# A change to a kernel

A Trainium2 kernel in raw Bass. Each change is traced through the code before it is run; then its result is given, and at the end why.

## The inputs

From the reference program:

~~~python
kernel_name = 'mk_flamingo_gated_d1_seqx_r4_2de49d'
~~~

The reference program's inputs, by name, type and shape:

~~~text
x: float32 [2, 1024, 256]
ctx_768: float32 [2, 64, 192]
mask_1x1xSxS2_bk0: bool [1, 1, 1024, 64]
g_xattn: float32 [1]
g_ffn: float32 [1]
L0_xattn_ln_gamma: float32 [256]
L0_xattn_ln_beta: float32 [256]
L0_xattn_Wq: float32 [256, 1024]
L0_xattn_Wkv: float32 [192, 2048]
L0_xattn_Wo: float32 [1024, 256]
L0_xattn_bo: float32 [256]
L0_ffn_gate_w: float32 [16, 256]
L0_ffn_w1: float32 [16, 256, 512]
L0_ffn_w2: float32 [16, 512, 256]
~~~

## The kernel

This version passes the check below. Parts that the changes do not touch are left out, as marked.

~~~python
from contextlib import ExitStack
import concourse.bass as bass
from concourse import mybir
F32 = mybir.dt.float32
F32R = mybir.dt.float32r
BF16 = mybir.dt.bfloat16
F16 = mybir.dt.float16
U32 = mybir.dt.uint32
I32 = mybir.dt.int32
U8 = mybir.dt.uint8
ALU = mybir.AluOpType
ACT = mybir.ActivationFunctionType
AX = mybir.AxisListType
P = 128
BATCH, SEQ, DIM = 2, 1024, 256
TOKENS = BATCH * SEQ
TILES = TOKENS // P
LAST = TILES - 1
DEEP = 3
PER_BATCH = SEQ // P
DC = DIM // P
KEYS, CTX = 64, 192
HEADS, HDIM = 16, 64
INNER = HEADS * HDIM
HC = INNER // P
HK = HEADS * KEYS
HALF = HK // 2
EXPERTS, FF = 16, 512
FC = FF // P
CAPACITY = int(1.25 * TOKENS * 2 / EXPERTS)
SLOT_TILES = -(-CAPACITY // P)
SLOTS = [min(P, CAPACITY - P * j) for j in range(SLOT_TILES)]
# ... lines 33 to 40 left out
class Count:
    def __init__(self, engine, sem):
        self.engine, self.sem, self.k = engine, sem, 0
    def done(self, instruction):
        self.k += 1
        instruction.then_inc(self.sem, 1)
        self.engine.wait_ge(self.sem, self.k)
    def mark(self, instruction):
        self.k += 1
        instruction.then_inc(self.sem, 1)
    def sync(self):
        wait(self.engine, self.sem, self.k)
def exists(t, n=TILES):
    return 0 <= t < n
def wait(engine, sem, value):
    if value > 0:
        engine.wait_ge(sem, value)
def build(nc, x, ctx_in, mask, g_xattn, g_ffn, ln_gamma, ln_beta, wq, wkv, wo, bo, gate_w, w1, w2, out):
# ... lines 59 to 63 left out
    w1_load = w1.rearrange("e (c p) f -> e p c f", p=P)
    w2_load = w2.rearrange("e (c p) d -> e p c d", p=P)
    with ExitStack() as held:
        def sb(name, shape, dt=F32):
            return held.enter_context(nc.sbuf_tensor(name, shape, dt))
        def pb(name, shape, dt=F32):
            return held.enter_context(nc.psum_tensor(name, shape, dt))
        def sem(name):
            return held.enter_context(nc.semaphore(name))
# ... lines 73 to 76 left out
        wo_sb = sb("wo_sb", [P, HC, DIM])
        ctxT = sb("ctxT", [P, 2, P])
        wqT = sb("wqT", [P, HC, DIM])
        diag = sb("diag", [P, 2 * HC * BATCH * P])
        k_diag, v_diag = (diag[:, k * HC * BATCH * P:(k + 1) * HC * BATCH * P].rearrange("p (c b m) -> p c b m", c=HC, b=BATCH)
                          for k in range(2))
        score_t = sb("score_t", [P, 2 * DC * BATCH * HK], F32R)
        value_t = sb("value_t", [P, 2 * BATCH * HC * DIM], F32R)
        n = DC * BATCH * HK
        score_w = [score_t[:, k * n:(k + 1) * n].rearrange("p (c b k) -> p c b k", c=DC, b=BATCH) for k in range(2)]
        value_w = [value_t[:, k * n:(k + 1) * n].rearrange("p (b c d) -> p b c d", b=BATCH, c=HC) for k in range(2)]
        ident = sb("ident", [P, P])
        ident_b = sb("ident_b", [P, P], BF16)
        before = sb("before", [P, P], BF16)
        ones_b = sb("ones_b", [P, P], BF16)
        iota_f = sb("iota_f", [P, EXPERTS])
        token = sb("token", [P, TILES], I32)
# ... lines 94 to 100 stand in the diff
        bo_row = sb("bo_row", [1, DIM])
        head0 = sb("head0", [1, P])
        gate_in = sb("gate_in", [EXPERTS + 2 * DC, DIM])
        gate_mean = sb("gate_mean", [EXPERTS, 2])
# ... lines 105 to 112 left out
        x_all = sb("x_all", [P, TILES, DIM])
        stats1 = sb("stats1", [P, TILES, 6])
        mv1 = sb("mv1", [P, TILES, 2])
        ln_a = sb("ln_a", [P, TILES])
        ln_b = sb("ln_b", [P, TILES])
        ln_c = sb("ln_c", [P, TILES])
        ln_d = sb("ln_d", [P, TILES])
        ln_r = sb("ln_r", [P, TILES])
        ln_nb = sb("ln_nb", [P, TILES])
# ... lines 122 to 157 left out
        raw1 = sb("raw1", [P, 2, DC, FF])
# ... lines 159 to 163 left out
        def w1_hl(p, k):
            return score_t[:, (4 * p + k) * 1024:(4 * p + k + 1) * 1024].rearrange("p (c f) -> p c f", c=DC)
# ... lines 166 to 172 left out
        def h_high_of(p):
            return h_both(p)[:, :, 0:CAPACITY]
        def h_low_of(p):
            return h_both(p)[:, :, CAPACITY + SLOTS[2]:]
        def h_third(p):
            return h_both(p)[:, :, 2 * P:2 * P + 2 * SLOTS[2]]
        def x_hl(p, k):
            n, at = DC * CAPACITY, 4 * FC * CAPACITY
            return value_t[:, at + (2 * p + k) * n:at + (2 * p + k + 1) * n].rearrange("p (c s) -> p c s", c=DC)
        ps_scores = pb("ps_scores", [P, 4, 512])
# ... lines 183 to 185 left out
        ps_x1T = ps_scores[:, 3, 0:DIM]
# ... lines 187 to 191 left out
        ps_logits = ps_scores[:, 2, 0:32].rearrange("p (a e) -> p a e", a=2)
        def count_bank(r):
            bank = ps_scores[:, 0, 0:32] if r >= LATE_PAIR else ps_scores[:, 2, 32:64]
            return bank.rearrange("p (a e) -> p a e", a=2)
        def h_at(t, h):
            if t == 0:
                return h_first[:, 2 * h:2 * h + 2]
            return ps_scores[:, 2 * h:2 * h + 2, 0:CAPACITY]
        def y_tile(e, k):
            if e == EXPERTS - 1:
                return ps_scores[:, k, 0:DIM]
            return ps_misc[:, 0:DIM] if k == 1 else ps_out[:, k // 2 * DIM:(k // 2 + 1) * DIM]
        ld_ctx, ld_wv, ld_wo = (sem(f"ld_{n}") for n in ("ctx", "wv", "wo"))
        ld_wk = [sem(f"ld_wk{n}") for n in range(2)]
        ld_wq = [sem(f"ld_wq{n}") for n in range(2)]
# ... lines 207 to 213 stand in the diff
        z1_ready, z1_turned, xn_ready, xn_split = sem("z1_ready"), sem("z1_turned"), sem("xn_ready"), sem("xn_split")
        scored, centred, low_ready, exped0, exped1 = (sem(n) for n in ("scored", "centred", "low_ready", "exped0", "exped1"))
        norm_ready, normed = sem("norm_ready"), sem("normed")
        turned, p_high, p_low, attended = sem("turned"), sem("p_high"), sem("p_low"), sem("attended")
        x1_ready, stats2_ready, ln2_ready = (sem(n) for n in ("x1_ready", "stats2_ready", "ln2_ready"))
        z2_ready, x1_turned, x1T_ready, logits, gated = (sem(n) for n in ("z2_ready", "x1_turned", "x1T_ready", "logits", "gated"))
        gated_read, shifted = sem("gated_read"), sem("shifted")
        x1_stored = [sem(f"x1_stored{k}") for k in range(2)]
        chosen_ready, counted, counts_read, slots_ready = (sem(n) for n in ("chosen_ready", "counted", "counts_read", "slots_ready"))
        spare_stored, empty_ready, empty_stored = sem("spare_stored"), sem("empty_ready"), sem("empty_stored")
        dispatched = [sem(f"dispatched{k}") for k in range(2)]
        dve_done, routing_done, pool_done = sem("dve_done"), sem("routing_done"), sem("pool_done")
        w1_loaded = [sem(f"w1_loaded{k}") for k in range(2)]
        w2_loaded = [sem(f"w2_loaded{k}") for k in range(2)]
        w1_high, w1_low, w2_high, w2_low = (sem(n) for n in ("w1_high", "w1_low", "w2_high", "w2_low"))
        fetched = [sem(f"fetched{k}") for k in range(GATHERS)]
        added = [sem(f"added{k}") for k in range(2)]
        xg_turned, x_high, x_low = sem("xg_turned"), sem("x_high"), sem("x_low")
        h_made, h_act, h_high, h_low = sem("h_made"), sem("h_act"), sem("h_high"), sem("h_low")
        y_made, y_ready, y_lowered, y_last = sem("y_made"), sem("y_ready"), sem("y_lowered"), sem("y_last")
        JOBS = [("ctx", 0)] + [("kr", n) for n in range(2)]
        JOBS += [("kt", 0), ("gate", 0), ("kt", 1)] + [("q", n) for n in range(HC // 2)]
        JOBS += [("score", n) for n in range(4)] + [("vr", n) for n in range(2)]
        N_FIRST = len(JOBS)
        JOBS += [("score", n) for n in range(4, 6)] + [("vt", n) for n in range(2)] + [("score", n) for n in range(6, HC)]
        N_KEYS = len(JOBS)
        JOBS += [("value", n) for n in range(HC)]
        N_JOBS = len(JOBS)
        JOB_OF = {job: n for n, job in enumerate(JOBS)}
        BANKS = [ps_scores[:, n] for n in range(4)], [ps_pT[:, 0], ps_pT[:, 1], ps_out[:, :], ps_scores[:, 3]]
# ... lines 244 to 246 left out
        NORMS = ((0, X_FIRST), (X_FIRST, TILES // 2), (TILES // 2, TILES - 4), (TILES - 4, TILES))
# ... lines 248 to 250 left out
        PAIRS = TILES // 2
# ... lines 252 to 255 left out
        def steps(step, job=None, jobs_after=None, end=TILES):
            jobs_after = jobs_after or JOBS_AFTER
            for s in range(-2, end):
                step(s, s % 2, s // 2)
                if job:
                    for n in jobs_after.get(s, ()):
# ... lines 262 to 267 stand in the diff
        @block.sync
        def _(sp):
            sp.dma_start(ctx_sb[:, :], ctx_in.rearrange("b m c -> (b m) c")).then_inc(ld_ctx, 16)
            for h in range(2):
                half = slice(h * INNER // 2, (h + 1) * INNER // 2)
                sp.dma_start(wkv_a[:, half], wkv[0:P, half]).then_inc(ld_wk[h], 16)
                sp.dma_start(wkv_b[:, half], wkv[P:CTX, half]).then_inc(ld_wk[h], 16)
            for h in range(2):
                half = slice(h * INNER // 2, (h + 1) * INNER // 2)
                sp.dma_start(wq_sb[:, :, half], wq[:, half].rearrange("(c p) n -> p c n", p=P)).then_inc(ld_wq[h], 16)
            sp.dma_start(wkv_a[:, INNER:], wkv[0:P, INNER:]).then_inc(ld_wv, 16)
            sp.dma_start(wkv_b[:, INNER:], wkv[P:CTX, INNER:]).then_inc(ld_wv, 16)
            sp.dma_start(x_all[:, 0:X_FIRST], x_load[:, 0:X_FIRST]).then_inc(ld_x[0], 16)
            sp.dma_start(x_all[:, X_FIRST:TILES // 2], x_load[:, X_FIRST:TILES // 2]).then_inc(ld_x[1], 16)
            sp.dma_start(mask8[:, :, :], mask_load).then_inc(ld_mask, 16)
            sp.dma_start(gates[:, 0:1], g_xattn.rearrange("(a n) -> a n", a=1).to_broadcast([P, 1])).then_inc(ld_small, 16)
            sp.dma_start(gates[:, 1:2], g_ffn.rearrange("(a n) -> a n", a=1).to_broadcast([P, 1])).then_inc(ld_small, 16)
            sp.dma_start(bo_row[:, :], bo.rearrange("(a n) -> a n", a=1)).then_inc(ld_small, 16)
            sp.dma_start(wo_sb[:, :, :], wo.rearrange("(c p) n -> p c n", p=P)).then_inc(ld_wo, 16)
            sp.dma_start(x_all[:, TILES // 2:], x_load[:, TILES // 2:]).then_inc(ld_x[2], 16)
            sp.wait_ge(idle_ready, 1)
            sp.dma_start(out[TOKENS:TOKENS + DUMMY, :].rearrange("(j p) d -> p j d", p=P),
                         zeros[:, None, :].to_broadcast([P, SLOT_TILES, DIM])).then_inc(spare_stored, 16)
            for e in range(2):
                sp.dma_start(raw1[:, e], w1_load[e]).then_inc(w1_loaded[e], 16)
            sp.wait_ge(empty_ready, 1)
            for k in range(SLOT_TILES):
                n = SLOTS[k]
                sp.dma_start(padded_init[k * P:k * P + n], empty[0:n, k, None, :].to_broadcast([n, EXPERTS, ROW])
                             ).then_inc(empty_stored, 16)
            def step(s, j, i):
                if s == 2:
                    sp.wait_ge(filled, N_JOBS)
                    for e in range(2):
                        sp.dma_start(raw2[:, e], w2_load[e]).then_inc(w2_loaded[e], 16)
                t, p = s - 3, (j + 1) % 2
                if exists(t):
                    sp.wait_ge(x1_ready, t + 1)
                    sp.dma_start(out[t * P:(t + 1) * P, :], x1[:, p]).then_inc(x1_stored[p], 16)
            steps(step, end=TILES + 3)
            for k in range(2):
                sp.wait_ge(dispatched[k], 64 * PAIRS // 2)
            def fetch(e):
                if exists(e, EXPERTS):
                    n = e - GATHERS
                    if n >= 0:
                        sp.wait_ge(added[n % 2], SLOT_TILES * 16 * (n // 2 + 1))
                    at, r = e * TOKENS, e % GATHERS
                    sp.dma_start(xg[:, r, 0:2], padded[at:at + 2 * P, :].rearrange("(k p) r -> p k r", p=P)
                                 ).then_inc(fetched[r], 16)
                    sp.dma_start(xg[0:SLOTS[2], r, 2], padded[at + 2 * P:at + CAPACITY, :]).then_inc(fetched[r], 16)
                    sp.dma_start(xg[SLOTS[2]:, r, 2, TOKEN:], padded[at + 2 * P:at + CAPACITY, TOKEN:]).then_inc(fetched[r], 16)
# ... lines 320 to 335 stand in the diff
            done = Count(pool, pool_done)
            done.done(pool.memset(ident[:, :], 0.0))
            done.done(pool.affine_select(out=ident[:, :], in_=ident[:, :], compare_op=ALU.not_equal, fill=1.0,
# ... lines 339 to 353 left out
            pool.iota(token[:, :], pattern=[[P, TILES]], base=0, channel_multiplier=1,
                      allow_small_or_imprecise_dtypes=True).then_inc(consts, 1)
            done.done(pool.memset(empty[:, :, :], 0.0))
            pool.iota(empty[:, :, TOKEN].bitcast(I32), pattern=[[P, SLOT_TILES]], base=TOKENS, channel_multiplier=1,
# ... lines 358 to 381 left out
            def dispatch(r, k, choices=(0, 1)):
                pool.wait_ge(z2_ready, 2 * r + k + 1)
                for q in choices:
                    pool.indirect_dma_start(padded, bass.IndirectOffsetOnAxis(ap=slot_row[:, r % 2, k, q:q + 1], axis=0),
                                            z2[:, (2 * r + k) % RING, q], None).then_inc(dispatched[r % 2], 16)
            def second_norm(t):
                p = t % 2
                pool.wait_ge(stats2_ready, t + 1)
                if t >= LATE_TILE:
                    pool.tensor_tensor(l2[:, p, 1:2], l2[:, p, 0:1], power[:, 0:1], ALU.pow).then_inc(ln2_ready, 1)
                    return
                wait(pool, z2_ready, t - 1)
                done.done(pool.tensor_tensor(l2[:, p, 0:1], mv2[:, p, 1:2], eps_c[:, :], ALU.add))
                done.done(pool.tensor_tensor(l2[:, p, 1:2], l2[:, p, 0:1], power[:, 0:1], ALU.pow))
                pool.tensor_scalar(l2[:, p, 2:3], mv2[:, p, 0:1], l2[:, p, 1:2], -1.0, ALU.mult, ALU.mult).then_inc(ln2_ready, 1)
            def normalise(t):
                p = t % DEEP
                pool.wait_ge(norm_ready, t + 1)
                pool.tensor_tensor(probs[:, p], probs[:, p], norm[:, t % 2, :, None].to_broadcast([P, HEADS, KEYS]),
                                   ALU.mult).then_inc(normed, 1)
            def step(s, j, i):
                if s == 0:
                    first_norms(*NORMS[1])
                def split():
                    t, p = s + 1, (j + 1) % 2
                    if exists(t):
                        pool.wait_ge(xn_ready, t + 1)
                        wait(pool, scored, 2 * (t - 1))
                        done.done(pool.tensor_copy(xn[:, p, 0], xn_full[:, :, :]))
                        pool.tensor_tensor(xn[:, p, 1], xn_full[:, :, :], xn[:, p, 0].bitcast(F32),
                                           ALU.subtract).then_inc(xn_split, 1)
                u, ju, iu = s - 1, (j + 1) % 2, (s - 1) // 2
                if 1 <= s <= 2:
                    normalise(s - 1)
                    split()
                else:
                    split()
                    if exists(u - 3):
                        second_norm(u - 3)
                    if exists(s - 1):
                        normalise(s - 1)
# ... lines 423 to 427 left out
                if exists(r, PAIRS):
                    if ju == 0:
                        mark_tokens(r)
                        pool.wait_ge(slots_ready, r + 1)
# ... lines 432 to 459 stand in the diff
            for e in range(EXPERTS):
                j, i, r = e % 2, e // 2, e % GATHERS
                pool.wait_ge(fetched[r], 48 * (e // GATHERS + 1))
                wait(pool, added[(j + 1) % 2], SLOT_TILES * 16 * (i + j))
                for k in range(SLOT_TILES):
                    if k == SLOT_TILES - 1:
                        pool.wait_ge(y_last, e + 1)
                    else:
# ... lines 468 to 473 stand in the diff
        def _(act):
            act.dma_start(gate_in[0:EXPERTS, :], gate_w).then_inc(ld_gate, 16)
            act.dma_start(gate_in[EXPERTS:EXPERTS + DC, 0:P], ln_gamma.rearrange("(c p) -> c p", p=P)).then_inc(ld_gate, 16)
            act.dma_start(gate_in[EXPERTS + DC:, 0:P], ln_beta.rearrange("(c p) -> c p", p=P)).then_inc(ld_gate, 16)
            def job(n, kind, a):
                act.wait_ge(filled, n + 1)
                bank = bank_of(n)
                if kind == "ctx":
                    op = act.activation(ctxT[:, 0], bank[:, 0:P], ACT.Copy)
                elif kind == "gate":
                    op = act.activation(small_t[:, 0:EXPERTS], bank[:, 0:EXPERTS], ACT.Copy)
                elif kind in ("kr", "vr"):
                    at = a * INNER // 2
                    op = act.activation(kv_rows[0:HDIM, 0 if kind == "kr" else 1, at:at + INNER // 2], bank[0:HDIM], ACT.Copy)
                elif kind in ("kt", "vt"):
# ... lines 489 to 493 left out
                    op = act.activation(to, bank[0:HDIM].rearrange("p (c b m) -> p c b m", c=4, b=BATCH), ACT.Copy,
                                        scale=-SCALE if kind == "kt" else 1.0)
                elif kind == "q":
                    op = act.activation(wqT[0:HDIM, 2 * a:2 * a + 2].rearrange("p c d -> p (c d)"), bank[0:HDIM], ACT.Copy)
                elif kind == "score":
                    c, q = a // (HC // 2), a % (HC // 2)
# ... lines 500 to 508 left out
            def copy_probs(t):
                for h in range(2):
                    act.wait_ge(turned, 2 * t + h + 1)
                    if h == 0:
                        wait(act, attended, t if t < LAST - 2 else t - 1)
                    if t == LAST - 2:
                        act.wait_ge(scored, 2 * TILES)
                    act.activation(pT_of(t, 0)[:, 4 * h:4 * h + 4].rearrange("p c n -> p (c n)"), ps_pT[:, h],
                                   ACT.Copy).then_inc(p_high, 1)
            def second_rows(t):
                p = t % 2
                act.wait_ge(ln2_ready, t + 1)
                bias = l2[:, p, 2:3]
                if t >= LATE_TILE:
                    bias = shift[:, p]
                    act.activation(bias, l2[:, p, 2:3], ACT.Copy, scale=l2[:, p, 1:2]).then_inc(shifted, 1)
                    act.wait_ge(shifted, t - LATE_TILE + 1)
                if t >= RING:
                    dispatch_done(act, (t - RING) // 2)
                act.activation(z2[:, t % RING, :, 0:DIM], x1[:, p, None, :].to_broadcast([P, 2, DIM]), ACT.Identity,
                               bias=bias, scale=l2[:, p, 1:2]).then_inc(z2_ready, 1)
            def copy_x1(t):
                act.wait_ge(x1_turned, t + 1)
                wait(act, logits, t)
                act.activation(x1T[:, :, :].rearrange("p c n -> p (c n)"), ps_x1T, ACT.Copy).then_inc(x1T_ready, 1)
            def gate_exp(t):
# ... lines 535 to 537 left out
                wait(act, gated_read, t - 1)
# ... lines 539 to 550 left out
            def step(s, j, i):
# ... lines 552 to 555 left out
                if exists(t):
                    act.wait_ge(z1_turned, t + 1)
                    wait(act, xn_split, t)
# ... lines 559 to 562 left out
                if exists(u - 4):
                    second_rows(u - 4)
                t = s + 2
                if exists(t):
                    wait(act, z1_turned, t)
# ... lines 568 to 572 left out
                if exists(u - 3):
                    copy_x1(u - 3)
# ... lines 575 to 578 left out
                if exists(s) and s < LAST:
                    later_exp(s, 8, HEADS)
            steps(step, job=job, jobs_after={-2: range(N_FIRST, N_FIRST + 2), -1: range(N_FIRST + 2, N_KEYS + 3), **VALUES_AFTER})
            copy_probs(LAST - 2)
# ... lines 583 to 595 stand in the diff
            gate_exp(LAST - 1)
            second_rows(LAST - 1)
            copy_x1(LAST)
            gate_exp(LAST)
            second_rows(LAST)
            act.wait_ge(gated, TILES)
            act.activation(act_scratch[:, :], minus[:, :], ACT.Gelu)
            def rows_high(t, j):
                if exists(t, EXPERTS):
                    act.wait_ge(xg_turned, t + 1)
                    act.activation(x_hl(j, 0), ps_pT[:, :, 0:CAPACITY], ACT.Copy).then_inc(x_high, 1)
            def expert(e, j, i):
# ... lines 608 to 627 stand in the diff
                        act.activation(y[0:SLOTS[k], j, k], y_tile(e, k)[0:SLOTS[k]], ACT.Copy,
                                       scale=xg[0:SLOTS[k], e % GATHERS, k, WEIGHT:WEIGHT + 1]).then_inc(y_ready, 1)
                if exists(e, EXPERTS):
                    wait(act, added[j], SLOT_TILES * 16 * i)
                    act.wait_ge(fetched[e % GATHERS], 48 * (e // GATHERS + 1))
                result(0)
                for t in SPLIT_W2.get(e, (e + 2,)):
                    if exists(t, EXPERTS):
                        wait(act, y_made, SLOT_TILES * (t - 2))
                        act.wait_ge(w2_loaded[t % 2], 16 * (t // 2 + 1))
                        act.activation(w2_hl(t % 3, 0), raw2[:, t % 2], ACT.Copy).then_inc(w2_high, 1)
                result(1)
                if exists(e, EXPERTS):
                    act.wait_ge(y_made, SLOT_TILES * (e + 1))
                    wait(act, y_last, e)
                    act.activation(y_low[:, :], y_tile(e, 2)[SLOTS[2]:], ACT.Copy,
                                   scale=xg[SLOTS[2]:, e % GATHERS, 2, WEIGHT:WEIGHT + 1]).then_inc(y_lowered, 1)
            expert_steps(expert)
        @block.vector
        def _(dve):
# ... lines 648 to 697 left out
            dve.tensor_scalar(gate_in[0:EXPERTS, :], gate_in[0:EXPERTS, :], gate_mean[:, 1:2], -1.0, ALU.subtract, ALU.mult
                              ).then_inc(gate_centred, 1)
# ... lines 700 to 719 left out
            def step(s, j, i):
# ... lines 721 to 724 left out
                begin = ju == 0 and exists(iu - 2, PAIRS) and s < LAST
                def low(h):
                    if exists(u - 2):
                        dve.wait_ge(p_high, 2 * (u - 2) + h + 1)
                        dve.tensor_tensor(pT[:, 1, 4 * h:4 * h + 4].rearrange("p c n -> p (c n)"), ps_pT[:, h],
                                          pT[:, 0, 4 * h:4 * h + 4].rearrange("p c n -> p (c n)").bitcast(F32),
                                          ALU.subtract).then_inc(p_low, 1)
# ... lines 732 to 746 left out
                if exists(t3):
                    dve.wait_ge(attended, t3 + 1)
                    wait(dve, x1_stored[p3], 16 * (iu - 2 + ju))
                    wait(dve, z2_ready, t3 - 1)
# ... lines 751 to 767 left out
                if exists(t3):
                    wait(dve, ln2_ready, t3 - 1)
# ... lines 770 to 781 left out
                if exists(t1):
                    nan = nan_row[:, t1 % PER_BATCH:t1 % PER_BATCH + 1]
                    done.sync()
                    wait(dve, normed, t1 - 1)
# ... lines 786 to 798 left out
                if exists(t):
                    src = [ps_scores[:, h].rearrange("p (n k) -> p n k", k=KEYS) for h in range(2)]
                    dve.wait_ge(scored, 2 * t + 1)
# ... lines 802 to 807 left out
                if exists(t):
                    done.sync()
                    wait(dve, turned, 2 * (t - DEEP + 1))
                    dve.tensor_tensor(probs[:, t % DEEP, 0:8], src[0], row_low[:, 0:8, None].to_broadcast([P, 8, KEYS]),
                                      ALU.subtract).then_inc(centred, 1)
                if exists(t):
                    dve.wait_ge(scored, 2 * t + 2)
# ... lines 815 to 835 left out
            def low_probs(t, h):
                dve.wait_ge(p_high, 2 * t + h + 1)
                dve.tensor_tensor(pT_of(t, 1)[:, 4 * h:4 * h + 4].rearrange("p c n -> p (c n)"), ps_pT[:, h],
                                  pT_of(t, 0)[:, 4 * h:4 * h + 4].rearrange("p c n -> p (c n)").bitcast(F32),
                                  ALU.subtract).then_inc(p_low, 1)
            def first_residual(t):
                p = t % 2
                dve.wait_ge(attended, t + 1)
                dve.wait_ge(x1_stored[p], 16 * (t // 2))
                dve.wait_ge(z2_ready, t - 1)
                dve.scalar_tensor_tensor(x1[:, p], attn_of(t), tgates[:, 0:1], x_all[:, t], ALU.mult, ALU.add).then_inc(x1_ready, 1)
                dve.wait_ge(x1_ready, t + 1)
                done.mark(dve.bn_stats(stats2[:, :], x1[:, p]))
            def second_stats(t):
                p = t % 2
                done.sync()
                dve.wait_ge(z2_ready, t - 1)
                done.done(dve.bn_aggr(mv2[:, p], stats2[:, :]))
                dve.tensor_scalar(l2[:, p, 2:3], mv2[:, p, 0:1], -1.0, None, ALU.mult)
                dve.tensor_scalar(l2[:, p, 0:1], mv2[:, p, 1:2], EPS, None, ALU.add).then_inc(stats2_ready, 1)
            def begin(r, a, b):
                dve.wait_ge(gated, 2 * r + b)
                link.done(dve.tensor_scalar(gden[:, a:b, :], gexp[:, a:b, :], 1.0, None, ALU.add))
                link.done(dve.reciprocal(prob0[:, a:b, :], gden[:, a:b, :]))
                dve.tensor_scalar(prob[:, a:b, :], prob0[:, a:b, :], -1.0, None, ALU.max).then_inc(gated_read, b - a)
                dve.wait_ge(gated_read, 2 * r + b)
                for k in range(a, b):
                    link.mark(dve.max(top[:, k], prob[:, k]))
            def find(a, b):
                link.sync()
                for k in range(a, b):
                    link.mark(dve.max_index(top_i[:, k], top[:, k], prob[:, k]))
            def choose(r, a, b):
# ... lines 869 to 871 left out
                with nc.allow_low_precision(reason="counts of 0, 1 and 2 are exact"):
# ... lines 873 to 892 left out
                                  ).then_inc(counts_read, 1)
            t, p = LAST, LAST % 2
            low_probs(LAST - 2, 0)
# ... lines 896 to 909 stand in the diff
            low_probs(LAST - 1, 1)
# ... lines 911 to 917 stand in the diff
            low_probs(LAST, 1)
            first_residual(LAST - 1)
            begin(PAIRS - 2, 0, 2)
            find(0, 2)
            second_stats(LAST - 1)
            link.sync()
            choose(PAIRS - 2, 0, 2)
            weigh(PAIRS - 2, 0, 2)
            counts_of(PAIRS - 2)
            place(PAIRS - 2, 0, 2, PAIRS - 1)
            first_residual(LAST)
            second_stats(LAST)
            begin(PAIRS - 1, 0, 1)
            find(0, 1)
            link.sync()
            choose(PAIRS - 1, 0, 1)
            weigh(PAIRS - 1, 0, 1)
            counts_of_one(0)
            place(PAIRS - 1, 0, 1, PAIRS)
            begin(PAIRS - 1, 1, 2)
            find(1, 2)
# ... lines 939 to 943 left out
            def rows_low(t, j):
                if exists(t, EXPERTS):
                    dve.wait_ge(x_high, t + 1)
                    dve.tensor_tensor(x_hl(j, 1), ps_pT[:, :, 0:CAPACITY], x_hl(j, 0).bitcast(F32), ALU.subtract).then_inc(x_low, 1)
            def expert(e, j, i):
# ... lines 949 to 973 stand in the diff
                        dve.tensor_tensor(w2_hl(t % 3, 1), raw2[:, t % 2], w2_hl(t % 3, 0).bitcast(F32), ALU.subtract
                                          ).then_inc(w2_low, 1)
                if exists(e, EXPERTS):
                    n = SLOTS[2]
                    wait(dve, added[j], SLOT_TILES * 16 * i)
                    dve.wait_ge(fetched[e % GATHERS], 48 * (e // GATHERS + 1))
                    dve.wait_ge(y_lowered, e + 1)
                    dve.scalar_tensor_tensor(y[0:n, j, 2], y_tile(e, 2)[0:n], xg[0:n, e % GATHERS, 2, WEIGHT:WEIGHT + 1], y_low[:, :], ALU.mult, ALU.add
                                             ).then_inc(y_last, 1)
            expert_steps(expert)
        @block.tensor
        def _(pe):
            def job(n, kind, a):
                bank = bank_of(n)
                wait(pe, out_act, n - 3)
                wait(pe, out_dve, n - 3)
# ... lines 990 to 994 left out
                elif kind == "gate":
                    pe.wait_ge(gate_centred, 1)
# ... lines 997 to 1060 left out
            def turn_probs(t):
# ... lines 1062 to 1066 left out
                for h in range(2):
                    wait(pe, p_low, 2 * (t - 1) + h + 1)
# ... lines 1069 to 1073 left out
            def score(t, h):
# ... lines 1075 to 1078 left out
                if h == 0:
                    pe.wait_ge(xn_split, t + 1)
                    wait(pe, centred, t)
                else:
                    wait(pe, exped1, t)
# ... lines 1084 to 1092 left out
                op.then_inc(scored, 1)
            def turn_x1(t):
                pe.wait_ge(x1_ready, t + 1)
                wait(pe, x1T_ready, t)
                for c in range(DC):
                    op = pe.transpose(ps_x1T[:, c * P:(c + 1) * P], x1[:, t % 2, c * P:(c + 1) * P], ident[:, :])
                op.then_inc(x1_turned, 1)
            def router(t):
                pe.wait_ge(x1T_ready, t + 1)
                wait(pe, gated, t)
                for c in range(DC):
                    op = pe.matmul(ps_logits[:, t % 2], x1T[:, c], gateT[c], start=c == 0, stop=c == DC - 1)
                op.then_inc(logits, 1)
            def attend(t, between):
                wait(pe, x1_ready, t if t < LAST - 2 else t - 1)
                for c in range(HC):
                    if c % 4 == 0:
                        pe.wait_ge(p_low, 2 * t + c // 4 + 1)
                    if c in between:
                        between[c]()
                    for a, b in PARTS:
                        mv = value_w[b][:, batch_of(t), c]
                        op = pe.matmul(attn_of(t), pT_of(t, a)[:, c], mv, start=c == 0 and (a, b) == PARTS[0],
                                       stop=c == HC - 1 and (a, b) == PARTS[-1])
                op.then_inc(attended, 1)
            def counts(r):
                if r >= LATE_PAIR:
                    pe.wait_ge(centred, TILES)
                    wait(pe, counts_read, r)
                else:
                    wait(pe, gated, 2 * r + 3)
                pe.wait_ge(chosen_ready, r + 1)
                to = count_bank(r)
                for k in range(2):
                    pe.matmul(to[:, k], ones_b[:, :], running[:, :], start=True, stop=False)
                    if k == 1:
                        pe.matmul(to[:, k], ones_b[:, :], both[:, 0], start=False, stop=False)
                    op = pe.matmul(to[:, k], before[:, :], both[:, k], start=False, stop=True)
                op.then_inc(counted, 1)
            def count_one(k):
                wait(pe, counts_read, PAIRS - 1 + k)
# ... lines 1134 to 1137 left out
            def step(s, j, i):
# ... lines 1139 to 1141 left out
                if ju == 0:
                    wait(pe, counts_read, iu - 2)
# ... lines 1144 to 1146 left out
                if exists(u - 3):
                    turn_x1(u - 3)
                if s == LAST:
                    turn_probs(LAST - 2)
                if exists(u - 2):
                    attend(u - 2, {HC // 2: lambda: router(u - 3)} if exists(u - 3) else {})
                if ju == 1 and exists(iu - 2, PAIRS):
                    counts(iu - 2)
                t = s + 2
                if exists(t):
                    pe.wait_ge(z1_ready, t + 1)
                    wait(pe, xn_ready, t)
                    for c in range(DC):
                        op = pe.transpose(ps_zT[:, c * P:(c + 1) * P], z1[:, c * P:(c + 1) * P], ident[:, :])
# ... lines 1161 to 1167 stand in the diff
            counts(PAIRS - 2)
            turn_x1(LAST)
            router(LAST)
            count_one(0)
            count_one(1)
            def turn(e, j, i):
                t = e + 2
                if exists(t, EXPERTS):
                    wait(pe, x_low, t)
                    pe.wait_ge(fetched[t % GATHERS], 48 * (t // GATHERS + 1))
                    for k in range(SLOT_TILES):
                        m = SLOTS[k]
# ... lines 1180 to 1191 stand in the diff
                            wait(pe, h_act if t == 1 else h_low, 2 * (t - 1) + f // 2 + 1)
                        for c in range(DC):
                            for a, b in PARTS:
                                op = pe.matmul(ps_scores[:, f, 0:CAPACITY], w1_hl(p, a)[:, c, f * P:(f + 1) * P],
                                               x_hl(p, b)[:, c], start=c == 0 and (a, b) == PARTS[0],
                                               stop=c == DC - 1 and (a, b) == PARTS[-1])
                        if f % 2 == 1:
                            op.then_inc(h_made, 1)
# ... lines 1200 to 1212 stand in the diff
                        op.then_inc(y_made, 1)
                    if e < EXPERTS - 1:
                        pe.wait_ge(y_ready, 2 * e + 1)
                    at = P * (SLOT_TILES - 1)
                    def third(f, low):
                        if low:
                            return pe.matmul(y_tile(e, 2)[0:SLOTS[2]], h_high_of(j)[:, f, at:], w2_hl(e % 3, 1)[:, f], start=False, stop=False)
                        return pe.matmul(y_tile(e, 2), h_third(j)[:, f], w2_hl(e % 3, 0)[:, f], start=f == 0, stop=f == FC - 1)
                    for f in range(FC - 1):
                        third(f, False)
                        third(f, True)
                    third(FC - 1, True)
                    third(FC - 1, False).then_inc(y_made, 1)
            def expert(e, j, i):
                if e < 0:
                    if e == -2:
                        keep_busy(40)
                        turn(e, j, i)
# ... lines 1231 to 1239 stand in the diff
def kernel(**inputs):
    import numpy as _np
    import concourse.bacc as _bacc
    from concourse import mybir as _mybir
# ... lines 1244 to 1254 left out
~~~

## The check

Each version is built for the chip and then run in the instruction-level simulator with its race detector on. The run must end, and the outputs must be finite and agree with the reference within bounds. A version can fail by a data race, a semaphore race, a deadlock, NaN or inf, wrong values, a read of memory that it has not written, or a refusal by the build. The simulator fills memory that was never written with NaN and refuses most reads of bytes that still belong to an earlier tile. The race detector takes semaphore waits and drains, with what follows from them, as order. Queue order serves between TensorE's matmuls and transposes, except in the row-tile case below; on another engine it does not order a compute instruction's write after an earlier compute instruction's read, whatever the distance. It also counts as data races, when nothing orders them, two engines on one PSUM bank and 32-partition quadrant, reads included; two matmuls from different row tiles of one tiling mode into one bank and quadrant; and two Pool instructions in which different Q7 cores both read or both write the same 16 partitions, the cores being counted from each operand's start partition. A wait on an engine's compute instruction covers its earlier compute instructions. Most reads of SBUF or PSUM bytes last written under another tensor's name are refused, padding included.

## Change 1, to the kernel above

~~~diff
--- before.py
+++ after.py
@@ -94,7 +94,7 @@
         zeros = sb("zeros", [P, DIM])
         power = sb("power", [P, TILES])
         minus = sb("minus", [P, 1])
-        sent = sb("sent", [P, 1])
+        sent = sb("sent", [P, EXPERTS])
         act_scratch = sb("act_scratch", [P, 1])
         gates = sb("gates", [P, 2])
         tgates = sb("tgates", [P, 2])
@@ -207,7 +207,7 @@
         ld_x = [sem(f"ld_x{n}") for n in range(3)]
         ld_gate, ld_small, ld_mask = (sem(f"ld_{n}") for n in ("gate", "small", "mask"))
         consts, diag0, idle_ready = sem("consts"), sem("diag0"), sem("idle_ready")
-        gate_centred, rows_sent = sem("gate_centred"), sem("rows_sent")
+        gate_centred, rows_sent, issued = sem("gate_centred"), sem("rows_sent"), sem("issued")
         filled, out_act, out_dve = sem("filled"), sem("out_act"), sem("out_dve")
         gates_ready, mask_ready = sem("gates_ready"), sem("mask_ready")
         stats1_ready, ln1_ready = sem("stats1_ready"), sem("ln1_ready")
@@ -262,6 +262,12 @@
                         job(n, *JOBS[n])
         def dispatch_done(engine, r):
             engine.wait_ge(dispatched[r % 2], 64 * (r // 2 + 1))
+        def halves(e):
+            if e == -1:
+                return ((0, 0), (0, 1))
+            mine = ((e, 1),) if e > 0 else ()
+            later = ((e + 1, 0),) if 0 <= e < EXPERTS - 1 else ()
+            return mine + later
         def expert_steps(step):
             for e in range(-4, EXPERTS):
                 step(e, e % 2, e // 2)
@@ -320,16 +326,18 @@
             for e in range(2):
                 fetch(e)
             def expert(e, j, i):
+                if e >= 1:
+                    sp.wait_ge(issued, e)
+                if e >= -1:
+                    fetch(e + 3)
+                n = e + 4
+                if 2 <= n < EXPERTS:
+                    sp.wait_ge(w1_low, n - 1)
+                    sp.dma_start(raw1[:, n % 2], w1_load[n]).then_inc(w1_loaded[n % 2], 16)
                 n = e + 3
                 if 2 <= n < EXPERTS:
                     sp.wait_ge(w2_low, n - 1)
                     sp.dma_start(raw2[:, n % 2], w2_load[n]).then_inc(w2_loaded[n % 2], 16)
-                n = e + 4
-                if 2 <= n < EXPERTS:
-                    sp.wait_ge(w1_low, n - 1)
-                    sp.dma_start(raw1[:, n % 2], w1_load[n]).then_inc(w1_loaded[n % 2], 16)
-                if e >= -1:
-                    fetch(e + 3)
             expert_steps(expert)
         @block.gpsimd
         def _(pool):
@@ -432,28 +440,29 @@
                         if r == 0:
                             pool.wait_ge(empty_stored, 16 * SLOT_TILES)
                     dispatch(r, ju)
-                    if s == LAST:
-                        dispatch(r, 1)
             steps(step)
+            dispatch(PAIRS - 4, 1, (0,))
+            normalise(LAST)
+            dispatch(PAIRS - 4, 1, (1,))
+            second_norm(LAST - 3)
             mark_tokens(PAIRS - 3)
-            normalise(LAST)
             mark_tokens(PAIRS - 2)
             pool.wait_ge(slots_ready, PAIRS - 2)
-            dispatch(PAIRS - 3, 0)
-            second_norm(LAST - 3)
-            dispatch(PAIRS - 3, 1, (0,))
+            dispatch(PAIRS - 3, 0, (0,))
             second_norm(LAST - 2)
-            dispatch(PAIRS - 3, 1, (1,))
+            dispatch(PAIRS - 3, 0, (1,))
+            dispatch(PAIRS - 3, 1)
             mark_tokens(PAIRS - 1)
             second_norm(LAST - 1)
             pool.wait_ge(slots_ready, PAIRS - 1)
-            dispatch(PAIRS - 2, 0)
+            dispatch(PAIRS - 2, 0, (0,))
             second_norm(LAST)
+            dispatch(PAIRS - 2, 0, (1,))
             dispatch(PAIRS - 2, 1)
             for k in range(2):
                 pool.wait_ge(slots_ready, PAIRS + k)
                 dispatch(PAIRS - 1, k)
-            pool.memset(sent[:, :], 0.0).then_inc(rows_sent, 1)
+            pool.memset(sent[:, EXPERTS - 1:], 0.0).then_inc(rows_sent, 1)
             for k in range(2):
                 pool.wait_ge(x1_stored[k], 16 * TILES // 2)
             pool.wait_ge(spare_stored, 16)
@@ -468,6 +477,8 @@
                         pool.wait_ge(y_ready, 2 * e + k + 1)
                     pool.indirect_dma_start(out, bass.IndirectOffsetOnAxis(ap=xg[0:SLOTS[k], r, k, TOKEN:TOKEN + 1].bitcast(U32), axis=0),
                                             y[0:SLOTS[k], j, k], None, compute_op=ALU.add).then_inc(added[j], 16)
+                if e < EXPERTS - 1:
+                    pool.memset(sent[:, e:e + 1], 0.0).then_inc(issued, 1)
             for k in range(2):
                 pool.wait_ge(added[k], SLOT_TILES * 16 * EXPERTS // 2)
         @block.scalar
@@ -583,13 +594,13 @@
             later_exp(LAST, 8, 12)
             gate_exp(LAST - 4)
             later_exp(LAST, 12, HEADS)
-            second_rows(LAST - 4)
             copy_probs(LAST - 1)
             copy_x1(LAST - 3)
+            second_rows(LAST - 4)
+            copy_probs(LAST)
             gate_exp(LAST - 3)
-            copy_probs(LAST)
+            copy_x1(LAST - 2)
             second_rows(LAST - 3)
-            copy_x1(LAST - 2)
             gate_exp(LAST - 2)
             second_rows(LAST - 2)
             copy_x1(LAST - 1)
@@ -608,20 +619,22 @@
                 if e == -1:
                     for t in range(2):
                         rows_high(t, t)
-                t = e + 1
-                if exists(t, EXPERTS):
-                    for h in range(2):
-                        act.wait_ge(h_made, 2 * t + h + 1)
-                        act.activation(h_at(t, h), ps_scores[:, 2 * h:2 * h + 2, 0:CAPACITY], ACT.Gelu).then_inc(h_act, 1)
+                def first_high(t, p):
+                    if exists(t, EXPERTS):
+                        act.wait_ge(w1_loaded[p], 16 * (t // 2 + 1))
+                        wait(act, h_made, 2 * (t - 1))
+                        if t < 2:
+                            act.wait_ge(scored, 2 * TILES)
+                        act.activation(w1_hl(p, 0), raw1[:, p], ACT.Copy).then_inc(w1_high, 1)
+                for t, h in halves(e):
+                    act.wait_ge(h_made, 2 * t + h + 1)
+                    act.activation(h_at(t, h), ps_scores[:, 2 * h:2 * h + 2, 0:CAPACITY], ACT.Gelu).then_inc(h_act, 1)
+                    if e > 0 and t == e:
+                        first_high(e + 2, j)
                 if e >= 0:
                     rows_high(e + 2, j)
-                t, p = e + 3, (j + 1) % 2
-                if exists(t, EXPERTS):
-                    act.wait_ge(w1_loaded[p], 16 * (t // 2 + 1))
-                    wait(act, h_made, 2 * (t - 1))
-                    if t < 2:
-                        act.wait_ge(scored, 2 * TILES)
-                    act.activation(w1_hl(p, 0), raw1[:, p], ACT.Copy).then_inc(w1_high, 1)
+                else:
+                    first_high(e + 3, (j + 1) % 2)
                 def result(k):
                     if exists(e, EXPERTS):
                         act.wait_ge(y_made, SLOT_TILES * e + k + 1)
@@ -896,14 +909,15 @@
             low_probs(LAST - 2, 1)
             dve.wait_ge(exped0, TILES)
             done.done(dve.tensor_reduce(row_sum[:, p, 0:8], probs[:, t % DEEP, 0:8], AX.X, ALU.add))
-            begin(PAIRS - 3, 0, 2)
-            find(0, 2)
+            first_residual(LAST - 3)
+            second_stats(LAST - 3)
             dve.wait_ge(exped1, TILES)
             done.done(dve.reciprocal(row_inv[:, :], row_sum[:, p]))
             nan = nan_row[:, t % PER_BATCH:t % PER_BATCH + 1]
             dve.wait_ge(normed, t - 1)
             dve.tensor_scalar(norm[:, p], row_inv[:, :], nan, None, ALU.add).then_inc(norm_ready, 1)
-            first_residual(LAST - 3)
+            begin(PAIRS - 3, 0, 2)
+            find(0, 2)
             link.sync()
             choose(PAIRS - 3, 0, 2)
             low_probs(LAST - 1, 0)
@@ -911,7 +925,6 @@
             weigh(PAIRS - 3, 0, 2)
             counts_of(PAIRS - 3)
             place(PAIRS - 3, 0, 2, PAIRS - 2)
-            second_stats(LAST - 3)
             first_residual(LAST - 2)
             second_stats(LAST - 2)
             low_probs(LAST, 0)
@@ -949,25 +962,27 @@
                 if e == -1:
                     for n in range(2):
                         rows_low(n, n)
-                t, p = e + 1, (j + 1) % 2
-                if exists(t, EXPERTS):
-                    for h in range(2):
-                        fs, n = slice(2 * h, 2 * h + 2), 2 * P
-                        dve.wait_ge(h_act, 2 * t + h + 1)
-                        wait(dve, y_made, SLOT_TILES * (t - 1))
-                        dve.tensor_copy(h_high_of(p)[:, fs], h_at(t, h)).then_inc(h_high, 1)
-                        dve.wait_ge(h_high, 2 * t + h + 1)
-                        dve.tensor_tensor(h_low_of(p)[:, fs], h_at(t, h)[:, :, 0:n], h_high_of(p)[:, fs, 0:n].bitcast(F32), ALU.subtract)
-                        dve.tensor_tensor(h_third(p)[:, fs, SLOTS[2]:], h_at(t, h)[:, :, n:], h_high_of(p)[:, fs, n:].bitcast(F32),
-                                          ALU.subtract).then_inc(h_low, 1)
+                def first_low(t, p):
+                    if exists(t, EXPERTS):
+                        if t == 0:
+                            dve.wait_ge(rows_sent, 1)
+                        dve.wait_ge(w1_high, t + 1)
+                        dve.tensor_tensor(w1_hl(p, 1), raw1[:, p], w1_hl(p, 0).bitcast(F32), ALU.subtract).then_inc(w1_low, 1)
+                for t, h in halves(e):
+                    fs, n, p = slice(2 * h, 2 * h + 2), 2 * P, t % 2
+                    dve.wait_ge(h_act, 2 * t + h + 1)
+                    wait(dve, y_made, SLOT_TILES * (t - 1))
+                    dve.tensor_copy(h_high_of(p)[:, fs], h_at(t, h)).then_inc(h_high, 1)
+                    dve.wait_ge(h_high, 2 * t + h + 1)
+                    dve.tensor_tensor(h_low_of(p)[:, fs], h_at(t, h)[:, :, 0:n], h_high_of(p)[:, fs, 0:n].bitcast(F32), ALU.subtract)
+                    dve.tensor_tensor(h_third(p)[:, fs, SLOTS[2]:], h_at(t, h)[:, :, n:], h_high_of(p)[:, fs, n:].bitcast(F32),
+                                      ALU.subtract).then_inc(h_low, 1)
+                    if e > 0 and t == e:
+                        first_low(e + 2, j)
                 if e >= 0:
                     rows_low(e + 2, j)
-                t, p = e + 3, (j + 1) % 2
-                if exists(t, EXPERTS):
-                    if t == 0:
-                        dve.wait_ge(rows_sent, 1)
-                    dve.wait_ge(w1_high, t + 1)
-                    dve.tensor_tensor(w1_hl(p, 1), raw1[:, p], w1_hl(p, 0).bitcast(F32), ALU.subtract).then_inc(w1_low, 1)
+                else:
+                    first_low(e + 3, (j + 1) % 2)
                 for t in SPLIT_W2.get(e, (e + 2,)):
                     if exists(t, EXPERTS):
                         dve.wait_ge(w2_high, t + 1)
@@ -1161,12 +1176,13 @@
                     op.then_inc(z1_turned, 1)
             steps(step, job=job, jobs_after={-2: range(N_FIRST + 2, N_KEYS), -1: range(N_KEYS, N_KEYS + 3), **VALUES_AFTER})
             turn_probs(LAST - 1)
-            attend(LAST - 2, {1: lambda: turn_x1(LAST - 3), HC - 3: lambda: router(LAST - 3), HC - 1: lambda: counts(PAIRS - 3)})
+            attend(LAST - 2, {3: lambda: turn_x1(LAST - 3), HC - 2: lambda: router(LAST - 3)})
+            counts(PAIRS - 3)
             turn_probs(LAST)
             attend(LAST - 1, {2: lambda: turn_x1(LAST - 2), HC - 2: lambda: router(LAST - 2)})
             attend(LAST, {2: lambda: turn_x1(LAST - 1), HC - 2: lambda: router(LAST - 1)})
+            turn_x1(LAST)
             counts(PAIRS - 2)
-            turn_x1(LAST)
             router(LAST)
             count_one(0)
             count_one(1)
@@ -1180,12 +1196,12 @@
                         for c in range(DC):
                             op = pe.transpose(ps_pT[:, c, k * P:k * P + m], xg[0:m, t % GATHERS, k, c * P:(c + 1) * P], ident[0:m, 0:m])
                     op.then_inc(xg_turned, 1)
-            def first_product(e, j, i):
+            def first_product(e, j, i, fs=range(FC)):
                 t, p = e + 1, (j + 1) % 2
                 if exists(t, EXPERTS):
                     pe.wait_ge(x_low, t + 1)
                     pe.wait_ge(w1_low, t + 1)
-                    for f in range(FC):
+                    for f in fs:
                         if e == -1 and f == FC // 2:
                             turn(e, j, i)
                         if f % 2 == 0:
@@ -1200,13 +1216,16 @@
             def second_product(e, j, i):
                 if exists(e, EXPERTS):
                     pe.wait_ge(w2_low, e + 1)
-                    pe.wait_ge(h_low, 2 * e + 2)
+                    pe.wait_ge(h_low, 2 * e + 1)
                     for k in range(SLOT_TILES - 1):
-                        if k == 0:
-                            wait(pe, y_last, e)
-                        else:
-                            wait(pe, y_ready, 2 * e)
+                        if e < EXPERTS - 1:
+                            if k == 0:
+                                wait(pe, y_last, e)
+                            else:
+                                wait(pe, y_ready, 2 * e)
                         for f in range(FC):
+                            if k == 0 and f == FC // 2:
+                                pe.wait_ge(h_low, 2 * e + 2)
                             for a, b in PARTS:
                                 op = pe.matmul(y_tile(e, k), (h_low_of(j) if a else h_high_of(j))[:, f, k * P:(k + 1) * P], w2_hl(e % 3, b)[:, f],
                                                start=f == 0 and (a, b) == PARTS[0], stop=f == FC - 1 and (a, b) == PARTS[-1])
@@ -1231,9 +1250,10 @@
                         keep_busy(8)
                     first_product(e, j, i)
                 else:
-                    first_product(e, j, i)
+                    first_product(e, j, i, range(FC // 2))
                     turn(e, j, i)
                     second_product(e, j, i)
+                    first_product(e, j, i, range(FC // 2, FC))
             expert_steps(expert)
 _INS = ['x', 'ctx_768', 'mask_1x1xSxS2_bk0', 'g_xattn', 'g_ffn', 'L0_xattn_ln_gamma', 'L0_xattn_ln_beta',
         'L0_xattn_Wq', 'L0_xattn_Wkv', 'L0_xattn_Wo', 'L0_xattn_bo', 'L0_ffn_gate_w', 'L0_ffn_w1', 'L0_ffn_w2']
~~~

### Trace

1. Hunks in order. `sent` widens from [P,1] to [P,EXPERTS]. Semaphore `issued` is new. Helper `halves(e)` is new. SP `expert` waits `issued`, then runs fetch, w1 load, w2 load in that order. The Pool tail splits dispatches around `normalise(LAST)` and the `second_norm` calls, moves the `rows_sent` memset to column 15, and adds a memset incrementing `issued` per expert. The ACT tail moves `second_rows(LAST - 4)`, `copy_probs(LAST)` and `copy_x1(LAST - 2)`; ACT `expert` follows `halves` with `first_high`. The DVE tail moves `first_residual(LAST - 3)`, `second_stats(LAST - 3)` and `begin`/`find` of PAIRS-3; DVE `expert` gets `first_low`. In the PE tail, `counts(PAIRS - 3)` moves behind `attend(LAST - 2)` and `turn_x1(LAST)` moves ahead of `counts(PAIRS - 2)`. PE `first_product` is halved, and `second_product` waits `h_low` in two steps.

2. `sent` and `issued`. Experts 0..14 write columns 0..14 and the `rows_sent` memset writes column 15, so no two writes meet. SP waits `issued` ≥ e for e = 1..15, and Pool makes 15 increments. Growth is 60 bytes per partition; the total cannot be formed from the printed lines.

3. SP order. Could the `issued` wait starve a load that expert e-1 needs? At e=1, the scatter of expert 0 needs rows 2 (fetched at SP e=-1), w1 of expert 2 (loaded at e=-2) and w2 of expert 2 (loaded at e=-1). All come before the wait. At middle e, the scatter of e-1 needs rows e+1 and the weights of e+1, issued at SP e-2 and e-3. It closes, apart from `SPLIT_W2`, whose lines are left out.

4. Expert halves. PE at e writes f=0,1 of expert e+1 into `ps_scores` banks 0,1 after `h_low` ≥ 2e+1, so DVE has finished half 0 of expert e. Then come turn and second product, then f=2,3 into banks 2,3 after `h_low` ≥ 2e+2. ACT and DVE handle (e,1), then (e+1,0). For e=5, `first_high(7)` waits `h_made` ≥ 12, which is both halves of expert 5, the last user of that `w1_hl` slot. For e=0 only (1,0) is handled, with w1 of expert 2 split at e=-1. For e=15, `y_tile` uses banks 0, 1 and 2. Banks 0,1 are free after `h_low` ≥ 31, and bank 2 is written after the `h_low` ≥ 32 wait at f=2. The removed `y_last`/`y_ready` waits guarded `ps_out` and `ps_misc`, which expert 15 does not write. No PSUM pairing stays open here.

5. Second-product reads. `h_low` ≥ 2e+1 covers f=0,1 of high, low and third, since a wait on an engine's compute instruction covers its earlier compute instructions. f=2,3 are first read after `pe.wait_ge(h_low, 2 * e + 2)`. This holds.

6. Pool tail. `dispatch(4,1)` is still issued once per choice. `normalise(15)` needs `norm_ready` 16, which DVE now gives after `first_residual(12)` and `second_stats(12)`. Those need `attended` 13 and `z2_ready` 11, both supplied by the step loops (`attend(12)` at s=15 and `second_rows(u - 4)`). No cycle appears.

7. PE `counts(PAIRS - 3)`, r=5, stands before `turn_probs(15)`. On the branch `wait(pe, gated, 2 * r + 3)`, that is 13, `gate_exp(12)` must run first. ACT now puts `copy_probs(LAST)` before `gate_exp(LAST - 3)`, and `copy_probs(15)` waits `turned` 31 from `turn_probs(15)`. That would be a cycle if `LATE_PAIR` exceeds 5. The value of `LATE_PAIR` is left out, so this remains possible only.

8. PE end of routing. The new order is `attend(LAST, ...)`, `turn_x1(LAST)`, `counts(PAIRS - 2)`, `router(LAST)`. What does `turn_x1(15)` wait on? `pe.wait_ge(x1_ready, t + 1)` is `x1_ready` ≥ 16. The 16th increment can only come from `first_residual(LAST)`, because each tile increments `x1_ready` once.

9. Where does DVE issue `first_residual(LAST)`? The unchanged DVE tail reads `choose(PAIRS - 2, 0, 2)`, `weigh(PAIRS - 2, 0, 2)`, `counts_of(PAIRS - 2)`, `place(PAIRS - 2, 0, 2, PAIRS - 1)`, `first_residual(LAST)`. So DVE must first get through `counts_of(6)`, the reader of the count bank that ends in `.then_inc(counts_read, 1)`.

10. What does `counts_of(6)` need? Its opening lines are left out, but it reads the PSUM counts that `counts(6)` makes, marked by `op.then_inc(counted, 1)`. `counted` has no other evident use than this read. Without such a wait the read would be unordered against the matmul, and the passing version has no race. So it waits for `counted` 7, from PE's `counts(PAIRS - 2)`.

11. Follow the queues. PE stands at `turn_x1(15)` waiting for `x1_ready` 16. `counts(6)` is behind it on the same instruction stream, and PE does not skip a waiting transpose to issue later matmuls: the Trainium skill's tensor-engine page says matmuls start in program order and only weight loads are pulled ahead. DVE stands in `counts_of(6)` waiting for `counted` 7, with `first_residual(15)` behind it on a strict FIFO. Neither can move. Before the change, `counts(6)` was issued first, which gave `counted`, then `place`, then `first_residual(15)`, then `turn_x1(15)`.

12. Can anything else release it? `x1_ready` is incremented by DVE alone in the printed lines, and `counted` by PE alone. Pool at `slots_ready` 7 waits behind `place(6)`, and ACT's `copy_x1(15)` waits `x1_turned` 16. Both are downstream of the cycle.

13. Weighing. The cycle of steps 8 to 11 holds on every schedule. The cycle of step 7 depends on an unseen constant and would also be a deadlock. The expert half-pipeline shows no fault and is not reached. The forecast is a hang in the routing tail, with PE waiting on `x1_ready` and DVE on `counted`.

Verdict before the run: it deadlocks (chance of passing: 3 in 100).

### Result

The version deadlocked.

~~~text
DeadlockException: Deadlock detected!
simulate(): machine quiescent with 8 timeline(s) still parked — deadlock:
  Core 0: PE waits for DVE, DVE waits for PE.
  Core 0: PE is stuck at I-4371 (EventSemaphore, just before kernel.py:1113): x1_ready (Sem141) is 15 and must be >= 16. DVE I-2670 (TensorScalarPtr, kernel.py:859) would add 1, but comes 9 instructions after I-2656, where DVE is stuck.
  Core 0: DVE is stuck at I-2656 (TensorTensor, kernel.py:730): counted (Sem154) is 6 and must be >= 7. PE I-4381 (Matmult, kernel.py:1145) would add 1, but comes 8 instructions after I-4371, where PE is stuck; 2 more instructions would add to it.
  Core 0: ACT is stuck at I-1520 (EventSemaphore, just before kernel.py:544): x1_turned (Sem145) is 15 and must be >= 16. PE I-4373 (Matmult, kernel.py:1113) would add 1, but comes 2 instructions after I-4371, where PE is stuck.
  Core 0: PL is stuck at I-661 (EventSemaphore, just before kernel.py:393): slots_ready (Sem156) is 6 and must be >= 7. DVE I-2662 (TensorScalarPtr, kernel.py:899) would add 1, but comes 4 instructions after I-2656, where DVE is stuck; 2 more instructions would add to it.
  Core 0: SP is stuck at I-111 (DMACopy, kernel.py:312): x1_ready (Sem141) is 15 and must be >= 16. DVE I-2670 (TensorScalarPtr, kernel.py:859) would add 1, but comes 9 instructions after I-2656, where DVE is stuck.
~~~

## Trying a fix

Steps 8 to 11 found this fault. PE parks in `turn_x1(LAST)` with `x1_ready` 15 of 16, DVE in `counts_of(PAIRS - 2)` with `counted` 6 of 7. The repair must issue `counts(PAIRS - 2)` ahead of `turn_x1(LAST)`; the other moves can stay.

~~~diff
--- before.py
+++ after.py
@@ -1182,6 +1182,6 @@
             attend(LAST - 1, {2: lambda: turn_x1(LAST - 2), HC - 2: lambda: router(LAST - 2)})
             attend(LAST, {2: lambda: turn_x1(LAST - 1), HC - 2: lambda: router(LAST - 1)})
+            counts(PAIRS - 2)
             turn_x1(LAST)
-            counts(PAIRS - 2)
             router(LAST)
             count_one(0)
~~~

`counts(PAIRS - 2)` needs `chosen_ready` 7, which DVE gives before `first_residual(LAST)`. Then `counted` 7 frees DVE, whose residual gives `x1_ready` 16, and the transpose frees ACT. The expert loop was never reached in the failed run. Its half-products, `issued` waits and the dropped `y_last` wait of expert 15 look ordered in the printed lines, but `SPLIT_W2` and `GATHERS` are unseen, so a hidden second fault is the main risk. Chance of passing: 86 in 100.

The patched version passed the check.

The run confirms that restoring `counts(PAIRS - 2)` first cures the deadlock and that the rest of the change passes; the patched version was not run on a chip. The patch gives up only the early transpose. "The repair must" is too strong: DVE could instead issue `first_residual(LAST)` ahead of `counts_of(PAIRS - 2)`, untried. That `choose` gives `chosen_ready` 7 rests on left-out lines.

## Why change 1 failed

The deciding rule, from code and message: each engine's stream stops at an unmet wait, so two streams that each put their wait before the other's increment never move. The kernel above was safe because `counts(PAIRS - 2)` stood first.

A chip would hang too: the waits are real semaphores, and the Trainium skill's page on debugging hangs lists unsatisfiable waits as a cause.

The trace in hindsight. The forecast was right, and steps 8 to 11 decided it.

One step is too general: step 4 gives PE's wait as `h_low` ≥ 2e+1 and 2e+2 for every e, but at e=0 (t=1) the printed wait is on `h_act`; its conclusion stands. Step 10 rested on the left-out opening of `counts_of`; the message confirms the wait it inferred.

Step 7's open doubt about `LATE_PAIR` is settled: `counts(PAIRS - 3)` ran, so that second cycle did not occur. Its order on PE is untouched in the patched version. The passing run also bears out what steps 3 to 5 conclude about the expert loop, which the failing run never reached.

To carry over. When a change swaps two calls on one engine, list every semaphore each call waits for and find the increment in the issue order of the engine that makes it. If the increment that the call now placed first needs stands behind a wait, direct or through other engines, on a count that only the call now placed second completes, the streams deadlock.
